# A change to a kernel

A Trainium2 kernel in Tile. Each change is traced through the code before it is run; then its result is given, and at the end why.

## The inputs

The reference program's inputs, by name, type and shape:

~~~text
x: float32 [2, 512, 64, 64]
L0_conv_W_q: float32 [512, 512]
L0_conv_b_q: float32 [512]
L0_conv_W_kv: float32 [512, 1024]
L0_conv_b_kv: float32 [1024]
L0_conv_temperature: float32 [8, 1, 1]
L0_conv_query_embedding: float32 [8, 1, 64]
L0_conv_learnable_tokens: float32 [8, 64, 9]
L0_conv_learnable_bias: float32 [8, 1, 9]
L0_conv_W_sr: float32 [512, 512]
L0_conv_b_sr: float32 [512]
L0_conv_ln_g: float32 [512]
L0_conv_ln_b: float32 [512]
L0_conv_W_proj: float32 [512, 512]
L0_conv_b_proj: float32 [512]
L1_conv_w_q: float32 [512, 512]
L1_conv_w_off1: float32 [64]
L1_conv_b_off1: float32 [64]
L1_conv_w_off2: float32 [2, 64]
L1_conv_w_kv: float32 [1024, 512]
L1_conv_w_out: float32 [512, 512]
L1_conv_b_out: float32 [512]
L2_conv_w1: float32 [32, 512]
L2_conv_b1: float32 [32]
L2_conv_w2: float32 [512, 32]
L2_conv_b2: float32 [512]
L3_conv_Wq: float32 [512, 512]
L3_conv_Wk: float32 [512, 512]
L3_conv_Wv: float32 [512, 512]
L3_conv_Wo: float32 [512, 512]
L3_conv_proj: float32 [256, 64]
~~~

## The kernel

This version passes the check below. Parts that the changes do not touch are left out, as marked.

~~~python
from contextlib import ExitStack
import concourse.bass as bass
import concourse.tile as tile
from concourse import mybir
from concourse._compat import with_exitstack
F32 = mybir.dt.float32
I32 = mybir.dt.int32
AF = mybir.ActivationFunctionType
ALU = mybir.AluOpType
AX = mybir.AxisListType
PSUM = bass.MemoryType.PSUM
P = 128
C = 512
KC = C // P
W = 64
N = W * W
TB = 512
NB = N // TB
NT = TB // P
# ... lines 20 to 30 stand in the diff
def bcast(ap, axis, n):
    a = ap.unsqueeze(axis)
    shape = list(a.shape)
    shape[axis] = n
    return a.to_broadcast(shape)
def in_turn(*gens):
    gens = list(gens)
    while gens:
        gens = [g for g in gens if next(g, gens) is not gens]
class General:
    risk = None
    def __init__(self, tc, cst, vec):
        self.tc, self.nc = tc, tc.nc
        self.cst, self.vec = cst, vec
        self.ident = cst[:, C_ID:C_ID + P]
        self.grp = cst[:, C_GRP:C_GRP + P]
        self.mean = cst[:, C_MEAN:C_MEAN + P]
        self.one = cst[:, C_ONE:C_ONE + P]
        self.e2 = cst[:, C_E2:C_E2 + 2]
        self.mhalf = cst[:, C_MH:C_MH + 16]
    def group_stats(self, X, sp, pp):
        nc = self.nc
        mv = sp.tile([P, KC, 2], F32, name="gn_mv")
        for kc in range(KC):
            st = sp.tile([P, NB, 6], F32, name="gn_st", bufs=2)
            for b in range(NB):
                nc.vector.bn_stats(st[:, b, :], X[:, kc, b * TB:(b + 1) * TB])
            nc.vector.bn_aggr(mv[:, kc, :], st.rearrange("p b s -> p (b s)"))
        ps = pp.tile([P, TB], F32, name="mm")
        nc.tensor.matmul(ps[:, :KC], self.grp, mv[:, :, 0], start=True, stop=True)
        nmean = sp.tile([P, KC], F32, name="gn_nmean")
        nc.scalar.mul(nmean, ps[:, :KC], -1.0)
        var = sp.tile([P, KC], F32, name="gn_var")
        nc.vector.tensor_tensor(var, mv[:, :, 0], nmean, ALU.add)
        nc.vector.tensor_tensor(var, var, var, ALU.mult)
        nc.vector.tensor_tensor(var, var, mv[:, :, 1], ALU.add)
        ps = pp.tile([P, TB], F32, name="mm")
        nc.tensor.matmul(ps[:, :KC], self.grp, var, start=True, stop=True)
        nc.vector.tensor_scalar(var, ps[:, :KC], 1e-5, None, ALU.add)
        rstd = sp.tile([P, KC], F32, name="gn_rstd")
        nc.gpsimd.tensor_tensor(rstd, var, self.mhalf[:, :KC], ALU.pow)
        return nmean, rstd, mv
    def scale_rows(self, w, rstd):
        for kc in range(KC):
            self.nc.vector.tensor_scalar(w[:, kc], w[:, kc], rstd[:, kc:kc + 1], None, ALU.mult)
    def shift_bias(self, dst, w, nmean, pp, add=None):
        nc = self.nc
        oc_n = dst.shape[1]
        ps = pp.tile([P, TB], F32, name="mm")
        for oc in range(oc_n):
            for kc in range(KC):
                nc.tensor.matmul(ps[:, oc:oc + 1], w[:, kc, oc * P:(oc + 1) * P],
                                 nmean[:, kc:kc + 1], start=(kc == 0), stop=(kc == KC - 1))
        if add is None:
            nc.vector.tensor_copy(dst, ps[:, :oc_n])
        else:
            nc.vector.tensor_tensor(dst, ps[:, :oc_n], add, ALU.add)
    def shift_row(self, dst, w, nmean, pp):
        nc = self.nc
        ps = pp.tile([P, TB], F32, name="mm")
        for kc in range(KC):
            nc.tensor.matmul(ps, nmean[:, kc:kc + 1].to_broadcast([P, P]), w[:, kc, :],
                             start=(kc == 0), stop=(kc == KC - 1))
        nc.vector.tensor_copy(dst, ps)
    def project(self, ps, w, X, blk):
        for kc in range(KC):
            self.nc.tensor.matmul(ps, w[:, kc, :], X[:, kc, blk * TB:(blk + 1) * TB],
                                  start=(kc == 0), stop=(kc == KC - 1))
    def head_norm(self, out, raw, sq, sp, pp):
        nc = self.nc
        n = raw.free_size() // P
        ps = pp.tile([P, TB], F32, name="mm")
        for t in range(n):
            nc.tensor.matmul(ps[:, 2 * t:2 * t + 2], sq[:, t * P:(t + 1) * P], self.e2,
                             start=True, stop=True)
        rn = sp.tile([P, 2 * NT], F32, name="hn_rn", bufs=2)
        nc.vector.tensor_scalar(rn[:, :2 * n], ps[:, :2 * n], 1e-24, None, ALU.max)
        nc.gpsimd.tensor_tensor(rn[:, :2 * n], rn[:, :2 * n], self.mhalf[:, :2 * n], ALU.pow)
        re = sp.tile([P, 2 * NT, HD], F32, name="hn_re", bufs=1)
        nc.vector.tensor_copy(re[:, :2 * n], bcast(rn[:, :2 * n], 2, HD))
        ps = pp.tile([P, TB], F32, name="mm")
        for t in range(n):
            nc.tensor.transpose(ps[:, t * P:(t + 1) * P],
                                re[:, 2 * t:2 * t + 2].rearrange("p h c -> p (h c)"), self.ident)
        src = ps[:, :n * P]
        if len(out.shape) == 3:
            src = src.rearrange("p (y x) -> p y x", x=W)
            raw = raw.rearrange("p (y x) -> p y x", x=W)
        nc.vector.tensor_tensor(out, raw, src, ALU.mult)
    def scores(self, pS, q, keys, h):
        lo = h * HD
        for t in range(NT):
            self.nc.tensor.matmul(pS[:, t, :], q[lo:lo + HD, t * P:(t + 1) * P],
                                  keys[lo:lo + HD, :], start=True, stop=True)
    def weighted(self, psO, prob, vals, h, sp, pp):
# ... lines 126 to 130 left out
            ps = pp.tile([P, TB], F32, name="mm")
# ... lines 132 to 141 left out
    def layer0(self, X, Y, sp_scale, tokT, d):
        tc, nc, vec = self.tc, self.nc, self.vec
        with tc.tile_pool(name="l0", bufs=1) as sp:
            xs = sp.tile([P, KC, NK], F32, name="xs")
            with tc.tile_pool(name="l0a", bufs=1) as wp, \
                    tc.tile_pool(name="l0p", bufs=4, space=PSUM) as pp:
                w = wp.tile([P, KC, C], F32, name="w_sr")
                nc.sync.dma_start(w, d["W_sr"].rearrange("(kc p) o -> p kc o", p=P))
                nmean, rstd, _ = self.group_stats(X, sp, pp)
                self.pooled_tokens(X, xs, w, nmean, rstd, wp, pp)
            with tc.tile_pool(name="l0b", bufs=2) as wp, \
                    tc.tile_pool(name="l0s", bufs=2, space=PSUM) as pps, \
                    tc.tile_pool(name="l0m", bufs=3, space=PSUM) as pp, \
                    tc.tile_pool(name="l0o", bufs=1, space=PSUM) as ppo:
# ... lines 156 to 165 left out
            with tc.tile_pool(name="l0c", bufs=1) as wp, \
                    tc.tile_pool(name="l0q", bufs=4, space=PSUM) as pp:
# ... lines 168 to 173 left out
                        ps = pp.tile([P, TB], F32, name="mm")
# ... lines 175 to 181 left out
    def pooled_tokens(self, X, xs, w, nmean, rstd, wp, pp):
        nc, vec = self.nc, self.vec
        self.scale_rows(w, rstd)
        bias = wp.tile([P, KC], F32, name="b_sr")
        self.shift_bias(bias, w, nmean, pp, vec[:, V_BSR:V_BSR + KC])
        for blk in range(NB):
            for oc in range(KC):
                ps = pp.tile([P, TB], F32, name="mm")
# ... lines 190 to 195 left out
                dst = xs[:, oc, blk * 32:(blk + 1) * 32]
# ... lines 197 to 199 left out
        ps = pp.tile([P, TB], F32, name="mm")
        for kc in range(KC):
# ... lines 202 to 204 left out
        sq = wp.tile([P, KC, NK], F32, name="ln_sq")
        nc.scalar.activation(sq, xs, AF.Square)
        ps = pp.tile([P, TB], F32, name="mm")
# ... lines 208 to 214 left out
        ps = pp.tile([P, TB], F32, name="mm")
# ... lines 216 to 219 left out
        for kc in range(KC):
            nc.vector.tensor_scalar(xs[:, kc], xs[:, kc], vec[:, V_LNG + kc:V_LNG + kc + 1],
                                    vec[:, V_LNB + kc:V_LNB + kc + 1], ALU.mult, ALU.add)
    def local_chunk(self, X, Y, cc, xs, nmean, rstd, sp_scale, tokT, taps, d, wp, pps, pp, ppo):
        nc, vec = self.nc, self.vec
        c0 = cc * P
        own, halo, made = {}, {}, {}
        def setup():
            w3 = wp.tile([P, 3, KC, P], F32, name="w3")
# ... lines 229 to 231 left out
            wk, wv = w3[:, 1], w3[:, 2]
            bk = vec[:, V_BK + cc:V_BK + cc + 1]
            ps = pp.tile([P, TB], F32, name="mm")
# ... lines 235 to 239 left out
            ksq = wp.tile([P, TB], F32, name="sq", bufs=1)
# ... lines 241 to 245 left out
            ps = pp.tile([P, TB], F32, name="mm")
# ... lines 247 to 250 left out
            nc.scalar.activation(vraw[:, :NK], ps[:, :NK], AF.Identity,
                                 bias=vec[:, V_BK + KC + cc:V_BK + KC + cc + 1])
            yield
            vp = wp.tile([P, 2, P], F32, name="vp")
            ps = pp.tile([P, TB], F32, name="mm")
# ... lines 256 to 264 left out
            ps = pp.tile([P, TB], F32, name="mm")
# ... lines 266 to 273 left out
        def projected(i, blk):
            ps = pp.tile([P, TB], F32, name="mm")
# ... lines 276 to 278 left out
            sq = wp.tile([P, TB], F32, name="sq", bufs=1)
            nc.scalar.activation(sq, ps, AF.Square, bias=own["b3"][:, i:i + 1])
            return raw, sq
        def keys(blk):
# ... lines 283 to 285 left out
            raw, sq = projected(1, blk)
            yield
            ps = pp.tile([P, TB], F32, name="mm")
# ... lines 289 to 304 left out
        def prepare(blk):
            if blk == 0:
                yield from setup()
                yield from keys(0)
            if blk + 1 < NB:
                yield from keys(blk + 1)
            kx = halo[blk][0]
            raw, sq = projected(0, blk)
            yield
            qn = wp.tile([P, TB], F32, name="qn", bufs=1)
            self.head_norm(qn, raw, sq, wp, pp)
            qs = wp.tile([P, TB], F32, name="qs")
            nc.vector.tensor_scalar(qs, qn, vec[:, V_QE + cc:V_QE + cc + 1],
                                    sp_scale[:, cc:cc + 1], ALU.add, ALU.mult)
            yield
            ps = pp.tile([P, TB], F32, name="mm")
            nc.tensor.matmul(ps[:18, :], tokT[:, cc, :], qn, start=True, stop=True)
            lt = wp.tile([18, TB], F32, name="lt")
            nc.scalar.activation(lt, ps[:18, :], AF.Identity,
                                 bias=vec[:18, V_LB + cc:V_LB + cc + 1])
            ps = pp.tile([P, TB], F32, name="mm")
            for k in range(9):
                dy, dx = divmod(k, 3)
                pr = wp.tile([P, TB], F32, name="prod", bufs=3)
                nc.vector.tensor_tensor(
                    pr.rearrange("p (y x) -> p y x", x=W),
                    qs.rearrange("p (y x) -> p y x", x=W),
                    kx[:, dy:dy + 8, dx:dx + W], ALU.mult)
                nc.tensor.matmul(ps[:18, :], self.cst[:, C_TAP + 8 - k:C_TAP + 26 - k], pr,
                                 start=(k == 0), stop=(k == 8))
                if k % 3 == 2:
                    yield
            loc = wp.tile([18, TB], F32, name="loc", tag="prod", bufs=3)
            nc.scalar.copy(loc, ps[:18, :])
            ps = pp.tile([P, TB], F32, name="mm")
            for t in range(NT):
                nc.tensor.transpose(ps[:, t * 18:(t + 1) * 18], loc[:, t * P:(t + 1) * P],
                                    self.ident[:18, :18])
            locT = wp.tile([P, NT, 18], F32, name="locT")
            nc.scalar.copy(locT, ps[:, :NT * 18].rearrange("p (t k) -> p t k", k=18))
            made[blk] = qs, lt, locT
            yield
# ... lines 347 to 349 left out
            psO = ppo.tile([P, TB], F32, name="psO")
            for h in range(2):
                pS = pps.tile([P, NT, NK], F32, name="pS")
# ... lines 353 to 375 left out
            ps = pp.tile([P, TB], F32, name="mm")
# ... lines 377 to 380 left out
            acc = wp.tile([P, TB], F32, name="acc", bufs=1)
            for k in range(9):
                dy, dx = divmod(k, 3)
                ps = pp.tile([P, TB], F32, name="mm")
# ... lines 385 to 396 left out
    def layer1(self, X, Y, d):
        tc, nc, vec = self.tc, self.nc, self.vec
        wkv = Y[:, 0, :].rearrange("p (kc o) -> p kc o", kc=KC)
        wo = Y[:, 1, :KC * C].rearrange("p (kc o) -> p kc o", kc=KC)
        nc.sync.dma_start(wkv, d["w_kv1"].rearrange("(kc p) o -> p kc o", p=P))
        nc.sync.dma_start(wo, d["w_out1"].rearrange("(kc p) o -> p kc o", p=P))
        with tc.tile_pool(name="l1", bufs=1) as sp:
# ... lines 404 to 408 left out
            with tc.tile_pool(name="l1f", bufs=1) as fp:
                feats = fp.tile([P, KC, NK], F32, name="feats")
                with tc.tile_pool(name="l1a", bufs=1) as wp, \
                        tc.tile_pool(name="l1p", bufs=3, space=PSUM) as pp, \
                        tc.tile_pool(name="l1k", bufs=1, space=PSUM) as ppk:
# ... lines 414 to 420 left out
                with tc.tile_pool(name="l1q", bufs=4, space=PSUM) as pp:
                    for oc in range(KC):
                        ps = pp.tile([P, TB], F32, name="mm")
# ... lines 424 to 429 left out
                        ps = pp.tile([P, TB], F32, name="mm")
# ... lines 431 to 435 left out
            with tc.tile_pool(name="l1b", bufs=2) as wp, \
                    tc.tile_pool(name="l1s", bufs=2, space=PSUM) as pps, \
                    tc.tile_pool(name="l1m", bufs=3, space=PSUM) as pp, \
                    tc.tile_pool(name="l1o", bufs=1, space=PSUM) as ppo:
# ... lines 440 to 442 left out
                        ps = pp.tile([P, TB], F32, name="mm")
# ... lines 444 to 447 left out
                        psO = ppo.tile([P, TB], F32, name="psO")
                        for h in range(2):
                            pS = pps.tile([P, NT, NK], F32, name="pS")
# ... lines 451 to 465 left out
    def add_projected(self, X, w, att, blk, pp, bias=None):
        nc = self.nc
        for oc in range(KC):
            ps = pp.tile([P, TB], F32, name="mm")
            for kc in range(KC):
                nc.tensor.matmul(ps, w[:, kc, oc * P:(oc + 1) * P], att[:, kc, :],
                                 start=(kc == 0), stop=(kc == KC - 1))
            xx = X[:, oc, blk * TB:(blk + 1) * TB]
            if bias is None:
                nc.vector.tensor_tensor(xx, xx, ps, ALU.add)
            else:
                nc.vector.scalar_tensor_tensor(xx, ps, bias[:, oc:oc + 1], xx, ALU.add, ALU.add)
    def sample_grid(self, X, wq, bq, grid, wp, pp):
        nc, vec = self.nc, self.vec
# ... lines 480 to 486 left out
        for cc in range(KC):
            ps = pp.tile([P, TB], F32, name="mm")
# ... lines 489 to 496 left out
                ps = pp.tile([P, TB], F32, name="mm")
# ... lines 498 to 509 left out
        nc.scalar.activation(hatx, hatx, AF.Abs, bias=xneg)
        nc.scalar.activation(hatx, hatx, AF.Relu, scale=-1.0, bias=1.0)
# ... lines 512 to 514 left out
        row = wp.tile([P, C], F32, name="q_row")
        self.shift_row(row, wq, nmean, pp)
        acc = ppk.tile([P, KC, TB], F32, name="acc")
        n_t = N // P
        for t in range(n_t):
            ps = pp.tile([P, TB], F32, name="mm")
# ... lines 521 to 536 left out
    def layer2(self, X, Y, d):
        tc, nc, vec = self.tc, self.nc, self.vec
        with tc.tile_pool(name="l2", bufs=1) as sp:
# ... lines 540 to 543 left out
            with tc.tile_pool(name="l2p", bufs=2, space=PSUM) as pp:
                c0, d0, wts = self.pool_weights(X, w1, w2, sp, pp)
            with tc.tile_pool(name="l2a", bufs=8, space=PSUM) as ppa:
# ... lines 547 to 549 left out
        nc, vec = self.nc, self.vec
        nmean, rstd, mv = self.group_stats(X, sp, pp)
        gap = sp.tile([P, KC], F32, name="gap")
        nc.vector.tensor_tensor(gap, mv[:, :, 0], nmean, ALU.add)
        nc.vector.tensor_tensor(gap, gap, rstd, ALU.mult)
        ps = pp.tile([P, TB], F32, name="mm")
        for kc in range(KC):
# ... lines 557 to 560 left out
        ps = pp.tile([P, TB], F32, name="mm")
# ... lines 562 to 625 left out
                    acc = ppa.tile([P, TB], F32, name="acc")
# ... lines 627 to 632 left out
    def layer3(self, X, Y, d, dst, after_keys):
        tc, nc, vec = self.tc, self.nc, self.vec
        load = lambda w, name: nc.sync.dma_start(w, d[name].rearrange("(kc p) o -> p kc o", p=P))
        with tc.tile_pool(name="l3", bufs=1) as sp:
            proj = sp.tile([P, NK], F32, name="proj")
            nc.sync.dma_start(proj, d["proj"])
            nc.vector.tensor_scalar(proj, proj, HD ** -0.25, None, ALU.mult)
            e2h = sp.tile([P, 2], F32, name="e2h")
            nc.vector.tensor_scalar(e2h, self.e2, 0.5 * HD ** -0.5, None, ALU.mult)
            ctxm = sp.tile([P, 2, NH, HD], F32, name="ctxm")
            ksum = sp.tile([P, NH, NK], F32, name="ksum")
            with tc.tile_pool(name="l3w", bufs=2) as ww:
                wk = ww.tile([P, KC, C], F32, name="w3")
                load(wk, "Wk3")
                wv = ww.tile([P, KC, C], F32, name="w3")
                load(wv, "Wv3")
                with tc.tile_pool(name="l3a", bufs=1) as wp:
                    diag = wp.tile([P, N // P, NH], F32, name="diag")
                    with tc.tile_pool(name="l3p", bufs=2, space=PSUM) as pps, \
                            tc.tile_pool(name="l3q", bufs=4, space=PSUM) as pp:
                        nmean, rstd, _ = self.group_stats(X, sp, pp)
                        self.feature_keys(X, Y, wk, nmean, rstd, proj, e2h, diag, wp, pps, pp)
                        wq = ww.tile([P, KC, C], F32, name="w3")
                        load(wq, "Wq3")
                        self.context(X, Y, wv, nmean, rstd, proj, diag, ctxm, ksum, wp, pps, pp)
                        wo = ww.tile([P, KC, C], F32, name="w3")
                        load(wo, "Wo3")
                if after_keys:
                    after_keys()
                with tc.tile_pool(name="l3b", bufs=2) as wp, \
                        tc.tile_pool(name="l3s", bufs=2, space=PSUM) as pps, \
                        tc.tile_pool(name="l3m", bufs=3, space=PSUM) as pp, \
                        tc.tile_pool(name="l3o", bufs=1, space=PSUM) as ppo:
                    self.feature_queries(X, wq, wo, nmean, rstd, proj, e2h, ctxm, ksum, dst, wp,
                                         pps, pp, ppo)
    def feature_keys(self, X, Y, wk, nmean, rstd, proj, e2h, diag, wp, pps, pp):
        nc = self.nc
        self.scale_rows(wk, rstd)
        bk = wp.tile([P, KC], F32, name="bk3")
        self.shift_bias(bk, wk, nmean, pp)
        top = wp.tile([P, NH, NB], F32, name="top")
        for blk in range(NB):
            for cc in range(KC):
                ps = pp.tile([P, TB], F32, name="mm")
# ... lines 677 to 681 left out
                for h in range(2):
                    pS = pps.tile([P, NT, NK], F32, name="pS")
                    self.scores(pS, k, proj, h)
                    nc.vector.tensor_reduce(top[:, 2 * cc + h, blk:blk + 1], pS, AX.XY, ALU.max)
        t8 = wp.tile([P, NH], F32, name="top8")
        nc.vector.tensor_reduce(t8, top, AX.X, ALU.max)
        ps = pp.tile([P, TB], F32, name="mm")
        nc.tensor.transpose(ps[:NH, :P], t8, self.ident)
        m8 = wp.tile([NH, 1], F32, name="m8")
        nc.vector.tensor_reduce(m8, ps[:NH, :P], AX.X, ALU.max)
        ps = pp.tile([P, TB], F32, name="mm")
# ... lines 693 to 696 left out
    def half_norms(self, dst, k, e2h, wp, pp):
        nc = self.nc
        sq = wp.tile([P, TB], F32, name="sq", bufs=2)
        nc.gpsimd.tensor_tensor(sq, k, k, ALU.mult)
        ps = pp.tile([P, TB], F32, name="mm")
# ... lines 702 to 705 left out
    def context(self, X, Y, wv, nmean, rstd, proj, diag, ctxm, ksum, wp, pps, pp):
        nc = self.nc
        self.scale_rows(wv, rstd)
        row = wp.tile([P, C], F32, name="v_row")
        self.shift_row(row, wv, nmean, pp)
        acc = wp.tile([HD + 1, NH, NK], F32, name="ctx")
        for blk in range(NB):
            va = wp.tile([P, NT, NH, HD + 1], F32, name="va", bufs=2)
            nc.gpsimd.memset(va[:, :, :, HD:], 1.0)
            for t in range(NT):
                lo = blk * TB + t * P
                ps = pp.tile([P, TB], F32, name="mm")
# ... lines 718 to 722 left out
            for g in range(NH):
                pS = pps.tile([P, NT, NK], F32, name="pS")
                self.scores(pS, Y[:, g // 2, blk * TB:(blk + 1) * TB], proj, g % 2)
                kf = wp.tile([P, NT, NK], F32, name="kf", bufs=2)
                for t in range(NT):
                    nc.scalar.activation(kf[:, t, :], pS[:, t, :], AF.Exp,
                                         bias=diag[:, blk * NT + t, g:g + 1])
                nc.vector.tensor_scalar(kf, kf, 1e-4, None, ALU.add)
                ps = pp.tile([P, TB], F32, name="mm")
# ... lines 732 to 739 left out
            ps = pp.tile([P, TB], F32, name="mm")
# ... lines 741 to 745 left out
            ps = pp.tile([P, TB], F32, name="mm")
# ... lines 747 to 750 left out
    def feature_queries(self, X, wq, wo, nmean, rstd, proj, e2h, ctxm, ksum, dst, wp, pps, pp, ppo):
        nc = self.nc
        self.scale_rows(wq, rstd)
        bq = wp.tile([P, KC], F32, name="bq3", bufs=1)
        self.shift_bias(bq, wq, nmean, pp)
        for blk in range(NB):
            att = wp.tile([P, KC, TB], F32, name="att", bufs=1)
            for cc in range(KC):
                ps = pp.tile([P, TB], F32, name="mm")
# ... lines 760 to 764 left out
                psO = ppo.tile([P, TB], F32, name="psO")
                for h in range(2):
                    g = 2 * cc + h
                    pS = pps.tile([P, NT, NK], F32, name="pS")
# ... lines 769 to 772 left out
                    qf = wp.tile([P, NT, NK], F32, name="qf")
# ... lines 774 to 787 left out
            lo = blk * TB
            nc.sync.dma_start(dst[:, :, lo:lo + TB], X[:, :, lo:lo + TB])
    def softplus(self, sp):
# ... lines 791 to 793 left out
        with self.tc.tile_pool(name="spl", bufs=1) as tp:
# ... lines 795 to 808 left out
class Net(General):
    def layer1(self, X, Y, d):
        tc, nc, vec = self.tc, self.nc, self.vec
        with tc.tile_pool(name="l1", bufs=1) as sp:
            wq = sp.tile([P, KC, C], F32, name="wq1")
            nc.sync.dma_start(wq, d["w_q1"].rearrange("(kc p) o -> p kc o", p=P))
            wkv = sp.tile([P, KC, 2 * C], F32, name="wkv1")
            nc.sync.dma_start(wkv, d["w_kv1"].rearrange("(kc p) o -> p kc o", p=P))
            bq = sp.tile([P, KC], F32, name="bq1")
            feats = sp.tile([P, KC, NK], F32, name="feats")
            with tc.tile_pool(name="l1a", bufs=1) as wp, \
                    tc.tile_pool(name="l1p", bufs=4, space=PSUM) as pp, \
                    tc.tile_pool(name="l1k", bufs=1, space=PSUM) as ppk:
                grid = wp.tile([P, 2, NK], F32, name="grid")
                nc.sync.dma_start(grid, d["grid"])
                nmean, rstd, _ = self.group_stats(X, sp, pp)
                self.scale_rows(wq, rstd)
                self.shift_bias(bq, wq, nmean, pp)
                ycoord, hatx = self.sample_grid(X, wq, bq, grid, wp, pp)
                self.query_and_sample(X, Y, wq, bq, ycoord, hatx, feats, wp, pp, ppk)
            with tc.tile_pool(name="l1c", bufs=1) as late:
                keys = late.tile([P, KC, NK], F32, name="keys")
                vals = late.tile([P, 2, C], F32, name="vals")
                with tc.tile_pool(name="l1q", bufs=4, space=PSUM) as pp:
                    for oc in range(KC):
                        ps = pp.tile([P, TB], F32, name="mm")
# ... lines 835 to 838 left out
                    for t in range(2):
                        ps = pp.tile([P, TB], F32, name="mm")
                        for kc in range(KC):
                            nc.tensor.matmul(ps, feats[:, kc, t * P:(t + 1) * P], wkv[:, kc, C:],
                                             start=(kc == 0), stop=(kc == KC - 1))
                        nc.vector.tensor_copy(vals[:, t, :], ps)
                    self.product_bound(Y, keys, sp, pp)
                with tc.tile_pool(name="l1b", bufs=2) as wp, \
                        tc.tile_pool(name="l1s", bufs=5, space=PSUM) as pp, \
                        tc.tile_pool(name="l1o", bufs=2, space=PSUM) as ppo, \
                        tc.tile_pool(name="l1d", bufs=1, space=PSUM) as ppd:
                    wo = wp.tile([P, KC, C], F32, name="wo1", bufs=1)
                    nc.sync.dma_start(wo, d["w_out1"].rearrange("(kc p) o -> p kc o", p=P))
                    steps = [(blk, cc) for blk in range(NB) for cc in range(KC)]
                    probs = {}
                    for i in range(len(steps) + 2):
                        if i < len(steps):
                            blk, cc = steps[i]
                            probs[i] = self.exponentials(Y[:, cc, blk * TB:(blk + 1) * TB],
                                                         keys[:, cc, :], wp, pp)
                        if 1 <= i <= len(steps):
                            blk, cc = steps[i - 1]
                            self.attended(Y[:, cc, blk * TB:(blk + 1) * TB], probs.pop(i - 1),
                                          vals[:, :, cc * P:(cc + 1) * P], wp, ppo, ppd)
                        if i >= 2 and steps[i - 2][1] == KC - 1:
                            blk = steps[i - 2][0]
                            self.add_projected(X, wo, Y[:, :, blk * TB:(blk + 1) * TB], blk, pp,
                                               vec[:, V_BOUT:V_BOUT + KC])
    def query_and_sample(self, X, Y, wq, bq, ycoord, hatx, feats, wp, pp, ppk):
        nc = self.nc
        acc = ppk.tile([P, KC, TB], F32, name="acc")
        n_t = N // P
        yneg = wp.tile([P, n_t], F32, name="yneg")
        nc.vector.tensor_scalar(yneg, self.cst[:, C_Y:C_Y + n_t], -1.0, None, ALU.mult)
        nc.vector.tensor_scalar(hatx, hatx, -1.0, None, ALU.mult)
        def query(blk):
            for cc in range(KC):
                ps = pp.tile([P, TB], F32, name="mm")
                self.project(ps, wq[:, :, cc * P:(cc + 1) * P], X, blk)
                nc.scalar.activation(Y[:, cc, blk * TB:(blk + 1) * TB], ps, AF.Identity,
                                     bias=bq[:, cc:cc + 1])
        query(0)
        for blk in range(NB):
            if blk + 1 < NB:
                query(blk + 1)
            for t in range(blk * NT, (blk + 1) * NT):
                wt = wp.tile([P, NH, NK], F32, name="wt", bufs=2)
                nc.scalar.activation(wt, ycoord, AF.Abs, bias=yneg[:, t:t + 1])
                nc.vector.tensor_scalar(wt, wt, -1.0, 0.0, ALU.add, ALU.min)
                nc.vector.tensor_tensor(wt, wt, hatx, ALU.mult)
                ps = pp.tile([P, TB], F32, name="mm")
                for cc in range(KC):
                    nc.tensor.transpose(ps[:, cc * P:(cc + 1) * P], Y[:, cc, t * P:(t + 1) * P],
                                        self.ident)
                q = wp.tile([P, C], F32, name="q_tok", bufs=2)
                nc.scalar.copy(q, ps)
                for g in range(NH):
                    cc, lo = g // 2, (g % 2) * HD
                    nc.tensor.matmul(acc[lo:lo + HD, cc, :NK], q[:, g * HD:(g + 1) * HD],
                                     wt[:, g, :], start=(t == 0), stop=(t == n_t - 1))
        nc.vector.tensor_copy(feats, acc[:, :, :NK])
    def product_bound(self, q, keys, sp, pp):
        nc = self.nc
        top = sp.tile([P, KC, 2], F32, name="top_qk")
        nc.vector.tensor_reduce(top[:, :, 0], q, AX.X, ALU.max, apply_absolute_value=True)
        nc.vector.tensor_reduce(top[:, :, 1], keys, AX.X, ALU.max, apply_absolute_value=True)
        nc.vector.tensor_tensor(top[:, :, 0], top[:, :, 0], top[:, :, 1], ALU.mult)
        ps = pp.tile([P, TB], F32, name="mm")
        nc.tensor.matmul(ps[:2, :KC], self.e2, top[:, :, 0], start=True, stop=True)
        self.at_most(ps[:2, :KC])
# ... lines 909 to 915 stand in the diff
        prob = [[wp.tile([P, TB], F32, name="prob", bufs=8) for _ in range(2)] for _ in range(2)]
        for j in range(2):
            pS = [pp.tile([P, TB], F32, name="mm") for _ in range(2)]
            for h in range(2):
                nc.tensor.matmul(pS[h], keys[h * HD:(h + 1) * HD, j * P:(j + 1) * P],
                                 q[h * HD:(h + 1) * HD, :], start=True, stop=True)
            for h in range(2):
                nc.scalar.activation(prob[h][j], pS[h], AF.Exp)
        total = [wp.tile([P, TB], F32, name="total", bufs=4) for _ in range(2)]
        for h in range(2):
            nc.gpsimd.tensor_tensor(total[h], prob[h][0], prob[h][1], ALU.add)
        return prob, total
    def attended(self, out, made, vals, wp, ppo, ppd):
        nc = self.nc
        prob, total = made
        psO = ppo.tile([P, TB], F32, name="psO")
        for j in range(2):
            for h in range(2):
                nc.tensor.matmul(psO[h * HD:(h + 1) * HD, :], vals[:, j, h * HD:(h + 1) * HD],
                                 prob[h][j], start=(j == 0), stop=(j == 1))
        psD = ppd.tile([P, TB], F32, name="psD")
        for h in range(2):
            nc.tensor.matmul(psD[h * HD:(h + 1) * HD, :], self.one[:, :HD], total[h], start=True,
                             stop=True)
# ... lines 940 to 945 stand in the diff
            top = sp.tile([P, 1], F32, name="top_risk")
            nc.vector.tensor_reduce(top, self.risk, AX.X, ALU.max)
            ps = pp.tile([P, TB], F32, name="mm")
            nc.tensor.transpose(ps[:1, :P], top, self.ident)
            nc.vector.tensor_reduce(top[:1, :], ps[:1, :P], AX.X, ALU.max)
        nc.vector.tensor_scalar(top[:1, :], top[:1, :], limit, None, ALU.is_gt)
        whole = sp.tile([1, 1], I32, name="whole_risk")
        nc.vector.tensor_copy(whole, top[:1, :])
        return nc.values_load(whole[0:1, 0:1])
@with_exitstack
def tile_net(ctx: ExitStack, tc: tile.TileContext, d, out, layers=4, batches=2, limit=LIMIT):
    nc = tc.nc
    cp = ctx.enter_context(tc.tile_pool(name="const", bufs=1))
    cst = cp.tile([P, C_N], F32, name="cst")
    nc.sync.dma_start(cst, d["cst"])
    vec = cp.tile([P, V_N], F32, name="vec")
    nc.sync.dma_start(vec, d["vec"])
    tokT = cp.tile([P, KC, 18], F32, name="tokT")
    nc.sync.dma_start(tokT, d["tok"])
    sp_scale = General(tc, cst, vec).softplus(cp)
    net = Net(tc, cst, vec)
    net.risk, net.risks = cp.tile([P, RISKS], F32, name="risk"), 0
    nc.vector.memset(net.risk, 0.0)
    whole_net(tc, net, d, out, sp_scale, tokT, layers, batches)
    with tc.If(net.risky(cp, limit) > 0):
        whole_net(tc, General(tc, cst, vec), d, out, sp_scale, tokT, layers, batches)
@with_exitstack
def whole_net(ctx: ExitStack, tc: tile.TileContext, net, d, out, sp_scale, tokT, layers, batches):
    nc = tc.nc
    bp = ctx.enter_context(tc.tile_pool(name="images", bufs=1))
    big = [bp.tile([P, KC, N], F32, name=f"big{i}") for i in range(2)]
    def load(X, b):
        src = d["x"][b].rearrange("(kc p) h w -> p kc (h w)", p=P)
        for kc in range(KC):
            nc.sync.dma_start(X[:, kc, :], src[:, kc, :])
    load(big[0], 0)
    for b in range(batches):
        X, Y = big[b % 2], big[(b + 1) % 2]
        dst = out[b].rearrange("(kc p) h w -> p kc (h w)", p=P)
        net.layer0(X, Y, sp_scale, tokT, d)
        if layers > 1:
            net.layer1(X, Y, d)
        if layers > 2:
            net.layer2(X, Y, d)
        if layers > 3:
            net.layer3(X, Y, d, dst, (lambda: load(Y, b + 1)) if b + 1 < batches else None)
        else:
            for kc in range(KC):
                nc.sync.dma_start(dst[:, kc, :], X[:, kc, :])
            if b + 1 < batches:
                load(Y, b + 1)
def arrays_of(i):
    import numpy as np
    f = np.float32
    p = np.arange(P)
    cst = np.zeros((P, C_N), f)
    cst[:, C_ID:C_ID + P] = np.eye(P)
    cst[:, C_GRP:C_GRP + P] = (p[:, None] // 16 == p[None, :] // 16) / 16
    cst[:, C_MEAN:C_MEAN + P] = 1 / 512
    cst[:, C_ONE:C_ONE + P] = 1
    cst[:, C_E2:C_E2 + 2] = p[:, None] // HD == np.arange(2)
    cst[:HD, C_TAP + 8] = 1
    cst[HD:, C_TAP + 17] = 1
# ... lines 1009 to 1014 stand in the diff
        return v.reshape(-1, P).T
    vec = np.zeros((P, V_N), f)
    b_kv = a["L0_conv_b_kv"]
    vec[:, V_BQ:V_BQ + 4] = cols(a["L0_conv_b_q"])
    vec[:, V_BK:V_BK + 8] = cols(b_kv)
    vec[:, V_BSR:V_BSR + 4] = cols(a["L0_conv_b_sr"])
    vec[:, V_LNG:V_LNG + 4] = cols(a["L0_conv_ln_g"])
    vec[:, V_LNB:V_LNB + 4] = cols(a["L0_conv_ln_b"])
    vec[:, V_QE:V_QE + 4] = cols(a["L0_conv_query_embedding"])
    vec[:, V_TEMP:V_TEMP + 4] = cols(np.repeat(a["L0_conv_temperature"].reshape(-1), HD))
    vec[:, V_WOFF] = np.tile(a["L1_conv_w_off1"], 2)
    vec[:, V_BOFF] = np.tile(a["L1_conv_b_off1"], 2)
    vec[:, V_BOUT:V_BOUT + 4] = cols(a["L1_conv_b_out"])
    vec[:, V_B2:V_B2 + 4] = cols(a["L2_conv_b2"])
    vec[:32, V_B1] = a["L2_conv_b1"]
    vec[:18, V_LB:V_LB + 4] = a["L0_conv_learnable_bias"].reshape(KC, 18).T
    vec[:, V_WOFF2:V_WOFF2 + 2] = np.tile(a["L1_conv_w_off2"].T, (2, 1))
    taps = (np.arange(18)[:, None, None]
            == 9 * (p[None, None, :] // HD) + np.arange(9)[None, :, None]).astype(f)
    tok = np.zeros((P, KC, 18), f)
    t = a["L0_conv_learnable_tokens"].reshape(KC, 2, HD, 9).transpose(1, 2, 0, 3)
    tok[:HD, :, :9] = t[0]
    tok[HD:, :, 9:] = t[1]
    arrays = {
        "x": a["x"], "cst": cst, "grid": np.broadcast_to(g, (P, 2, NK)).astype(f),
        "vec": vec, "tok": tok,
        "taps": taps, "bproj_row": a["L0_conv_b_proj"][None, :],
        "W_q": a["L0_conv_W_q"], "W_kv": a["L0_conv_W_kv"], "W_sr": a["L0_conv_W_sr"],
        "W_proj": a["L0_conv_W_proj"],
        "w_q1": a["L1_conv_w_q"].T, "w_kv1": a["L1_conv_w_kv"].T, "w_out1": a["L1_conv_w_out"].T,
        "w1": a["L2_conv_w1"].T, "w2": a["L2_conv_w2"].T,
        "Wq3": a["L3_conv_Wq"], "Wk3": a["L3_conv_Wk"], "Wv3": a["L3_conv_Wv"],
        "Wo3": a["L3_conv_Wo"], "proj": np.tile(a["L3_conv_proj"].T, (2, 1)),
    }
    return {f"in_{k}": np.ascontiguousarray(v) for k, v in arrays.items()}
def build(arrays, layers=4, batches=2, limit=LIMIT):
    import concourse.bacc as bacc
    nc = bacc.Bacc("TRN2", target_bir_lowering=False, num_devices=1)
    d = {k[3:]: nc.dram_tensor(k, v.shape, mybir.dt.from_np(v.dtype), kind="ExternalInput").ap()
         for k, v in arrays.items()}
    out = nc.dram_tensor("out", (2, C, W, W), F32, kind="ExternalOutput").ap()
# ... lines 1056 to 1058 left out
def kernel(**inputs):
    from concourse.bass_utils import run_bass_kernel_spmd
# ... lines 1061 to 1063 left out
~~~

## The check

Each version is built for the chip and then run in the instruction-level simulator with its race detector on. The run must end, and the outputs must be finite and agree with the reference within bounds. A version can fail by a data race, a semaphore race, a deadlock, NaN or inf, wrong values, a read of memory that it has not written, or a refusal by the build. The simulator fills memory that was never written with NaN and refuses most reads of bytes that still belong to an earlier tile. Tile gives a tile its slot at its first write; tiles of one tag take their slots in the order in which the code first writes them, while other ready work may be reordered; a deadlock over slots is found when the kernel is built.

## Change 1, to the kernel above

~~~diff
--- before.py
+++ after.py
@@ -20,11 +20,11 @@
 NH = 8
 HD = 64
 NK = 256
-LIMIT = 40.0
+LIMIT = 30.0
 RISKS = 16
-C_ID, C_GRP, C_MEAN, C_ONE, C_E2, C_TAP, C_Y, C_X, C_MH = (
-    0, 128, 256, 384, 512, 514, 540, 572, 573)
-C_N = 589
+C_ID, C_GRP, C_MEAN, C_ONE, C_E2, C_TAP, C_Y, C_X, C_MH, C_ROW = (
+    0, 128, 256, 384, 512, 514, 540, 572, 573, 589)
+C_N = 717
 V_BQ, V_BK, V_BSR, V_LNG, V_LNB, V_QE, V_TEMP = 0, 4, 12, 16, 20, 24, 28
 V_WOFF, V_BOFF, V_BOUT, V_B2, V_B1, V_LB, V_WOFF2 = 32, 33, 34, 38, 42, 43, 47
 V_N = 49
@@ -909,7 +909,9 @@
     def at_most(self, bounds):
         nc = self.nc
         n = bounds.shape[0]
-        nc.vector.tensor_reduce(self.risk[:n, self.risks:self.risks + 1], bounds, AX.X, ALU.max)
+        nc.vector.tensor_reduce(self.risk[:n, self.risks:self.risks + 1], bounds,
+                                (AX.X, AX.XY, AX.XYZ)[len(bounds.shape) - 2], ALU.max,
+                                apply_absolute_value=True)
         self.risks += 1
     def exponentials(self, q, keys, wp, pp):
         nc = self.nc
@@ -940,6 +942,281 @@
         r = wp.tile([P, TB], F32, name="recip")
         nc.vector.reciprocal(r, psD)
         nc.vector.tensor_tensor(out, psO, r, ALU.mult)
+    def layer3(self, X, Y, d, dst, after_keys):
+        tc, nc, vec = self.tc, self.nc, self.vec
+        load = lambda w, name: nc.sync.dma_start(w, d[name].rearrange("(kc p) o -> p kc o", p=P))
+        with tc.tile_pool(name="l3", bufs=1) as sp:
+            proj = sp.tile([P, NK], F32, name="proj")
+            nc.sync.dma_start(proj, d["proj"])
+            nc.vector.tensor_scalar(proj, proj, HD ** -0.25, None, ALU.mult)
+            e2h = sp.tile([P, 32], F32, name="e2h")
+            nc.vector.memset(e2h, 0.0)
+            nc.vector.tensor_scalar(e2h[:, :2], self.e2, 0.5 * HD ** -0.5, None, ALU.mult)
+            ctxm = sp.tile([P, 2, NH, HD], F32, name="ctxm")
+            ksum = sp.tile([P, 2, NH], F32, name="ksum")
+            ends = sp.tile([P, 2, P], F32, name="ends")
+            with tc.tile_pool(name="l3w", bufs=2) as ww:
+                wk = ww.tile([P, KC, C], F32, name="w3")
+                load(wk, "Wk3")
+                wv = ww.tile([P, KC, C], F32, name="w3")
+                load(wv, "Wv3")
+                with tc.tile_pool(name="l3a", bufs=2) as wp, \
+                        tc.tile_pool(name="l3p", bufs=8, space=PSUM) as pp:
+                    nmean, rstd, mv = self.group_stats(X, sp, pp)
+                    self.key_context(X, Y, wk, wv, nmean, rstd, mv, proj, e2h, ctxm, ksum, wp, pp)
+                    self.context_ends(ctxm, ksum, ends, wp, pp)
+                if after_keys:
+                    after_keys()
+                wq = ww.tile([P, KC, C], F32, name="w3")
+                load(wq, "Wq3")
+                wo = ww.tile([P, KC, C], F32, name="w3")
+                load(wo, "Wo3")
+                with tc.tile_pool(name="l3b", bufs=2) as wp, \
+                        tc.tile_pool(name="l3m", bufs=5, space=PSUM) as pp, \
+                        tc.tile_pool(name="l3o", bufs=2, space=PSUM) as ppo, \
+                        tc.tile_pool(name="l3d", bufs=1, space=PSUM) as ppd:
+                    self.query_outputs(X, wq, wo, nmean, rstd, proj, e2h, ctxm, ksum, ends, dst,
+                                       wp, pp, ppo, ppd)
+    def projected_squares(self, X, w, bias, blk, out, sqs, wp, pp):
+        nc = self.nc
+        for cc in range(KC):
+            ps = pp.tile([P, TB], F32, name="mm")
+            self.project(ps, w[:, :, cc * P:(cc + 1) * P], X, blk)
+            k = out[:, cc, :]
+            nc.scalar.activation(k, ps, AF.Identity, bias=bias[:, cc:cc + 1])
+            sq = wp.tile([P, TB], F32, name="sq", bufs=4)
+            nc.gpsimd.tensor_tensor(sq, k, k, ALU.mult)
+            sqs.append(sq)
+            yield
+    def half_norm_columns(self, sqs, e2h, wp, pp):
+        nc = self.nc
+        ps = pp.tile([P, TB], F32, name="mm")
+        for cc in range(KC):
+            nc.tensor.matmul(ps[32 * cc:32 * cc + 32, :], e2h, sqs[cc], start=True, stop=True)
+        rows = sqs[0]
+        nc.scalar.copy(rows, ps)
+        ps = pp.tile([P, TB], F32, name="mm")
+        for t in range(NT):
+            nc.tensor.transpose(ps[:, t * P:(t + 1) * P], rows[:, t * P:(t + 1) * P], self.ident)
+        return ps.rearrange("p (t c r) -> p t c r", t=NT, r=32)[:, :, :, :2]
+    def token_scores(self, k, proj, pp):
+        nc = self.nc
+        pS = [[], []]
+        for i in range(2):
+            for h in range(2):
+                pS[h].append(pp.tile([P, 2, NK], F32, name="mm"))
+            for t in range(2):
+                for h in range(2):
+                    lo = h * HD
+                    tok = (2 * i + t) * P
+                    nc.tensor.matmul(pS[h][i][:, t, :], k[lo:lo + HD, tok:tok + P],
+                                     proj[lo:lo + HD, :], start=True, stop=True)
+        return pS
+    def key_context(self, X, Y, wk, wv, nmean, rstd, mv, proj, e2h, ctxm, ksum, wp, pp):
+        nc = self.nc
+        lent = [Y[:, i // 2, i % 2 * 4 * TB:(i % 2 + 1) * 4 * TB] for i in range(8)]
+        self.scale_rows(wk, rstd)
+        self.scale_rows(wv, rstd)
+        bk = wp.tile([P, KC], F32, name="bk3", bufs=1)
+        self.shift_bias(bk, wk, nmean, pp)
+        row = wp.tile([P, C], F32, name="v_row", bufs=1)
+        self.shift_row(row, wv, nmean, pp)
+        gap = wp.tile([P, KC], F32, name="gap3", bufs=1)
+        nc.vector.tensor_tensor(gap, mv[:, :, 0], nmean, ALU.add)
+        vmean = wp.tile([P, C], F32, name="v_mean", bufs=1)
+        self.shift_row(vmean, wv, gap, pp)
+        top = wp.tile([P, NH, 2 * NB], F32, name="top", bufs=1)
+        acc = wp.tile([P, KC, NK], F32, name="ctx_acc", bufs=1)
+        asum = wp.tile([P, 2, NK], F32, name="ctx_sum", bufs=1)
+        made = {}
+        def prepare(blk):
+            ks, sqs = wp.tile([P, KC, TB], F32, name="k"), []
+            yield from self.projected_squares(X, wk, bk, blk, ks, sqs, wp, pp)
+            cols = self.half_norm_columns(sqs, e2h, wp, pp)
+            ed = wp.tile([P, NT, NH], F32, name="ed")
+            nc.scalar.activation(ed.rearrange("p t (c h) -> p t c h", h=2), cols, AF.Exp,
+                                 scale=-1.0)
+            va = lent[blk % 2].rearrange("p (t h c) -> p t h c", t=NT, h=NH)
+            for t in range(NT):
+                yield
+                lo = blk * TB + t * P
+                ps = pp.tile([P, TB], F32, name="mm")
+                for kc in range(KC):
+                    nc.tensor.matmul(ps, X[:, kc, lo:lo + P], wv[:, kc, :], start=(kc == 0),
+                                     stop=(kc == KC - 1))
+                v = va[:, t].rearrange("p h c -> p (h c)")
+                nc.vector.tensor_tensor(v, ps, row, ALU.add)
+                nc.gpsimd.tensor_tensor(va[:, t], va[:, t], bcast(ed[:, t, :], 2, HD), ALU.mult)
+            made[blk] = ks, ed, va
+            yield
+        def contract(blk):
+            ks, ed, va = made.pop(blk)
+            kf = {}
+            for cc in range(KC):
+                pS = self.token_scores(ks[:, cc], proj, pp)
+                for h in range(2):
+                    f = lent[2 + cc]
+                    f = f[:, h * 2 * TB:(h + 1) * 2 * TB].rearrange("p (t m) -> p t m", t=NT)
+                    kf[2 * cc + h] = f
+                    for i in range(2):
+                        nc.vector.tensor_reduce(
+                            top[:, 2 * cc + h, 2 * blk + i:2 * blk + i + 1], pS[h][i], AX.XY,
+                            ALU.max)
+                        nc.scalar.activation(f[:, 2 * i:2 * i + 2, :], pS[h][i], AF.Exp)
+                yield
+                ps = pp.tile([P, TB], F32, name="mm")
+                for t in range(NT):
+                    for h in range(2):
+                        nc.tensor.matmul(ps[h * HD:(h + 1) * HD, :NK], va[:, t, 2 * cc + h, :],
+                                         kf[2 * cc + h][:, t, :], start=(t == 0),
+                                         stop=(t == NT - 1))
+                if blk == 0:
+                    nc.vector.tensor_copy(acc[:, cc, :], ps[:, :NK])
+                else:
+                    nc.vector.tensor_tensor(acc[:, cc, :], acc[:, cc, :], ps[:, :NK], ALU.add)
+                if cc % 2:
+                    ps = pp.tile([P, TB], F32, name="mm")
+                    for t in range(NT):
+                        for i in range(4):
+                            g = 2 * cc - 2 + i
+                            nc.tensor.matmul(ps[32 * i:32 * i + 1, :NK], ed[:, t, g:g + 1],
+                                             kf[g][:, t, :], start=(t == 0), stop=(t == NT - 1))
+                    for i in range(4):
+                        dst = asum[32 * i:32 * i + 1, cc // 2, :]
+                        if blk == 0:
+                            nc.vector.tensor_copy(dst, ps[32 * i:32 * i + 1, :NK])
+                        else:
+                            nc.vector.tensor_tensor(dst, dst, ps[32 * i:32 * i + 1, :NK], ALU.add)
+                yield
+        in_turn(prepare(0))
+        for blk in range(NB):
+            in_turn(contract(blk), *([prepare(blk + 1)] if blk + 1 < NB else []))
+        t8 = wp.tile([P, NH], F32, name="top8", bufs=1)
+        nc.vector.tensor_reduce(t8, top, AX.X, ALU.max)
+        ps = pp.tile([P, TB], F32, name="mm")
+        nc.tensor.transpose(ps[:NH, :P], t8, self.ident)
+        m8 = wp.tile([NH, 1], F32, name="m8", bufs=1)
+        nc.vector.tensor_reduce(m8, ps[:NH, :P], AX.X, ALU.max)
+        ps = pp.tile([P, TB], F32, name="mm")
+        nc.tensor.matmul(ps[:, :NH], m8.to_broadcast([NH, P]), self.ident[:NH, :NH], start=True,
+                         stop=True)
+        self.at_most(ps[:, :NH])
+        lost = wp.tile([P, NH], F32, name="lost", bufs=1)
+        nc.scalar.activation(lost, ps[:, :NH], AF.Exp)
+        nc.vector.tensor_scalar(lost, lost, 1e-4 * N, None, ALU.mult)
+        lv = wp.tile([P, NH, HD], F32, name="lost_v", bufs=1)
+        nc.vector.tensor_tensor(lv, vmean.rearrange("p (h c) -> p h c", c=HD), bcast(lost, 2, HD),
+                                ALU.mult)
+        for j in range(2):
+            ps = pp.tile([P, TB], F32, name="mm")
+            for cc in range(KC):
+                nc.tensor.transpose(ps[:, cc * P:(cc + 1) * P], acc[:, cc, j * P:(j + 1) * P],
+                                    self.ident)
+            nc.vector.tensor_tensor(ctxm[:, j], ps.rearrange("p (h c) -> p h c", c=HD), lv,
+                                    ALU.add)
+            ps = pp.tile([P, TB], F32, name="mm")
+            for i in range(4):
+                for u in range(2):
+                    nc.tensor.matmul(ps[:, 4 * u + i:4 * u + i + 1],
+                                     asum[32 * i:32 * i + 1, u, j * P:(j + 1) * P],
+                                     self.one[32 * i:32 * i + 1, :1], start=True, stop=True)
+            nc.vector.tensor_tensor(ksum[:, j, :], ps[:, :NH], lost, ALU.add)
+    def context_ends(self, ctxm, ksum, ends, wp, pp):
+        nc = self.nc
+        for i, src in enumerate((ctxm, bcast(ksum, 3, HD))):
+            ps = pp.tile([P, TB], F32, name="mm")
+            for j in range(2):
+                nc.tensor.matmul(ps, self.one, src[:, j], start=(j == 0),
+                                 stop=(j == 1))
+            for cc in range(KC):
+                q = slice(32 * cc, 32 * cc + 32)
+                nc.vector.scalar_tensor_tensor(ends[q, i, :], ps[q, cc * P:(cc + 1) * P], 1e-4,
+                                               self.cst[q, C_ROW:C_ROW + P], ALU.mult, ALU.mult)
+    def query_outputs(self, X, wq, wo, nmean, rstd, proj, e2h, ctxm, ksum, ends, dst, wp, pp, ppo,
+                      ppd):
+        nc = self.nc
+        self.scale_rows(wq, rstd)
+        bq = wp.tile([P, KC], F32, name="bq3", bufs=1)
+        self.shift_bias(bq, wq, nmean, pp)
+        tops = wp.tile([P, N // P, NH], F32, name="tops", bufs=1)
+        lost = wp.tile([P, N // P, NH], F32, name="losts", bufs=1)
+        wide = [wp.tile([P, NT, P], F32, name=f"wide{i}", bufs=1) for i in range(2)]
+        for w in wide:
+            nc.gpsimd.memset(w, 0.0)
+        made = {}
+        def prepare(blk):
+            qs, sqs = wp.tile([P, KC, TB], F32, name="q"), []
+            ts = slice(blk * NT, (blk + 1) * NT)
+            for _ in self.projected_squares(X, wq, bq, blk, qs, sqs, wp, pp):
+                yield
+                cc = len(sqs) - 1
+                pS = self.token_scores(qs[:, cc], proj, pp)
+                for h in range(2):
+                    for i in range(2):
+                        lo = blk * NT + 2 * i
+                        nc.vector.tensor_reduce(tops[:, lo:lo + 2, 2 * cc + h:2 * cc + h + 1],
+                                                pS[h][i], AX.X, ALU.max)
+                yield
+            cols = self.half_norm_columns(sqs, e2h, wp, pp)
+            nc.vector.tensor_tensor(lost[:, ts].rearrange("p t (c h) -> p t c h", h=2), cols,
+                                    tops[:, ts].rearrange("p t (c h) -> p t c h", h=2), ALU.add)
+            w = wide[blk % 2]
+            nc.scalar.activation(w.rearrange("p t (c r) -> p t c r", r=32)[:, :, :, :2],
+                                 lost[:, ts].rearrange("p t (c h) -> p t c h", h=2), AF.Exp)
+            yield
+            ps = pp.tile([P, TB], F32, name="mm")
+            for t in range(NT):
+                nc.tensor.transpose(ps[:, t * P:(t + 1) * P], w[:, t, :], self.ident)
+            rows = wp.tile([P, TB], F32, name="lost_rows")
+            nc.scalar.copy(rows, ps)
+            made[blk] = qs, rows
+            yield
+        def attend(blk):
+            qs, rows = made.pop(blk)
+            made_f = {}
+            for i in range(KC + 1):
+                if i < KC:
+                    made_f[i] = self.query_features(qs[:, i], proj, wp, pp)
+                    yield
+                if i:
+                    cc = i - 1
+                    f = made_f.pop(cc)
+                    psD = ppd.tile([P, TB], F32, name="psD")
+                    psO = ppo.tile([P, TB], F32, name="psO")
+                    r2 = slice(32 * cc, 32 * cc + 2)
+                    nc.tensor.matmul(psD, ends[r2, 1, :], rows[r2, :], start=True, stop=False)
+                    nc.tensor.matmul(psO, ends[r2, 0, :], rows[r2, :], start=True, stop=False)
+                    for ps, src in ((psD, bcast(ksum, 3, HD)), (psO, ctxm)):
+                        for j in range(2):
+                            for h in range(2):
+                                nc.tensor.matmul(ps[h * HD:(h + 1) * HD, :],
+                                                 src[:, j, 2 * cc + h, :], f[h][j], start=False,
+                                                 stop=(j == 1), skip_group_check=True)
+                    r = wp.tile([P, TB], F32, name="recip", bufs=1)
+                    nc.vector.reciprocal(r, psD)
+                    nc.vector.tensor_tensor(qs[:, cc, :], psO, r, ALU.mult)
+                    yield
+            self.add_projected(X, wo, qs, blk, pp)
+            lo = blk * TB
+            nc.sync.dma_start(dst[:, :, lo:lo + TB], X[:, :, lo:lo + TB])
+            yield
+        in_turn(prepare(0))
+        for blk in range(NB):
+            in_turn(attend(blk), *([prepare(blk + 1)] if blk + 1 < NB else []))
+        self.at_most(tops)
+        self.at_most(lost)
+    def query_features(self, q, proj, wp, pp):
+        nc = self.nc
+        f = [[wp.tile([P, TB], F32, name="qf", bufs=8) for _ in range(2)] for _ in range(2)]
+        for j in range(2):
+            pS = [pp.tile([P, TB], F32, name="mm") for _ in range(2)]
+            for h in range(2):
+                lo = h * HD
+                nc.tensor.matmul(pS[h], proj[lo:lo + HD, j * P:(j + 1) * P], q[lo:lo + HD, :],
+                                 start=True, stop=True)
+            for h in range(2):
+                nc.scalar.activation(f[h][j], pS[h], AF.Exp)
+        return f
     def risky(self, sp, limit):
         nc = self.nc
         with self.tc.tile_pool(name="risk", bufs=1, space=PSUM) as pp:
@@ -1009,6 +1286,7 @@
     cst[:, C_Y:C_Y + 32] = 2 * np.arange(32) + p[:, None] // W
     cst[:, C_X] = p % W
     cst[:, C_MH:C_MH + 16] = -0.5
+    cst[:, C_ROW:C_ROW + P] = p[:, None] % 32 == p[None, :] // HD
     g = np.stack(np.meshgrid(np.arange(16), np.arange(16), indexing="ij")).reshape(1, 2, NK)
     a = {k: np.asarray(v) for k, v in i.items()}
     def cols(v):
~~~

### Trace

1. Hunks, in order.
- Constants: LIMIT 40 to 30; C_ROW = 589; cst widens to 717 columns.
- `at_most`: axis chosen by rank, absolute value added; writes `risk[:n, risks]`.
- `Net.layer3`: SBUF pools l3, l3w, l3a, l3b; PSUM pools l3p (8), then l3m/l3o/l3d (5+2+1); wq and wo load after `after_keys`.
- `projected_squares`, `half_norm_columns`, `token_scores`: tags mm and sq (bufs=4).
- `key_context`: Y lent as scratch; tags k, ed, top, ctx_acc, ctx_sum, lost, lost_v.
- `context_ends`: writes `ends` from `ctxm` and a broadcast `ksum`.
- `query_outputs`, `query_features`: tags q, tops, losts, wide0/1, lost_rows, qf (bufs=8), recip, psD, psO.
- `arrays_of`: fills C_ROW, 128 columns, 589..716.

2. SBUF per partition, key phase. Images: 2 × 4 × 4096 × 4 = 131072. Const: cst 2868, vec 196, tokT 288, small tiles, about 3600. l3: proj 1024, e2h 128, ctxm 4096, ksum 64, ends 1024, group statistics about 500, together about 6900. l3w: 2 × 8192 = 16384. l3a: k 16384, sq 8192, v_row 2048, v_mean 2048, top 512, ctx_acc 4096, ctx_sum 2048, lost_v 2048, ed 256, small about 200, together about 37800. Sum about 195800, far below about 208 KiB (212992).

3. SBUF, query phase. The fixed part is 131072 + 3600 + 6900 + 16384 = 157956. l3b: q 16384, sq 8192, tops 1024, losts 1024, wide 4096, lost_rows 4096, qf 16384, recip 2048, bq3 32 = 53280. Sum 211236, leaving 1756 bytes under 212992. The `softplus` tiles in `cp` are left out, and the usable figure is only approximate. It fits on the printed lines, narrowly. PSUM is 8 banks in each phase, each tile 2 KiB, `[P, 2, NK]` included.

4. Risk columns. Per batch: one in `product_bound`, one in `key_context`, two in `query_outputs`. Two batches give 8 of RISKS = 16. `tops` has rank 3, so AX.XY yields [P, 1].

5. Lent Y. `lent[i]` is `Y[:, i // 2, i % 2 * 2048 : ...]`, 2048 columns each. va uses lent[0] and lent[1] as 4 × 8 × 64. f uses lent[2..5], each half as 4 × 256. The ranges are disjoint, and `load(Y, b + 1)` is traced after them on the same tile, so Tile orders it.

6. Slots of mm, key phase. Each `contract` turn takes four pS tiles, whose readers follow in the same turn. Each `prepare` turn reads its own ps before yielding. Nothing is held over a yield, so 8 slots suffice. In the query phase `token_scores` needs four of five slots; the earlier holders are released by readers that do not wait on those matmuls. sq: four live tiles, four slots; `rows = sqs[0]` is released after the transposes. qf: `made_f[i]` and `made_f[i-1]` make eight live, and `made_f[i-1]` is consumed before i+1 is traced. No cycle arises.

7. Unwritten reads. `top[:, 2cc+h, 2blk+i]` covers 8 × 16. `half_norm_columns` writes all four quadrants with M = 32, since e2h is zero past column 2. `asum` is written and read only on partitions 0, 32, 64, 96. `ends[q, i, :]` covers all partitions. `wide` is zeroed by memset before its exp writes. Every read has a writer.

8. Interleaved groups. In `contract`, groups h = 0, 1 share a bank on partitions 0–63 and 64–127. The sums use partitions 32i, one quadrant each. The Trainium skill, "PSUM — Partial Sum Buffer", states that groups in different quadrants of one bank are independent, so each `start=(t == 0)` clears only its own bits. For psD and psO, one start matmul covers all 128 partitions and the later ones add where the bits are set.

9. Row tiles in `token_scores` and `query_features`. h = 0 reads partitions 0–63 and h = 1 reads 64–127, which are different row tiles. They write `pS[h][i]` or `pS[h]`, separate live tiles and so separate banks. This one is closed by `pS[h].append(pp.tile(...))`.

10. Row tiles in the ksum step. One tile is taken, `ps = pp.tile([P, TB], F32, name="mm")`, and then:
`nc.tensor.matmul(ps[:, 4 * u + i:4 * u + i + 1], asum[32 * i:32 * i + 1, u, j * P:(j + 1) * P], self.one[32 * i:32 * i + 1, :1], start=True, stop=True)`.
With j = 0: i = 0 writes columns 0 and 4 from partition 0; i = 1 writes columns 1 and 5 from partition 32; i = 2 writes 2 and 6 from partition 64; i = 3 writes 3 and 7 from partition 96. K = 1 each time, so the row tiles are (0,0), (32,0), (64,0), (96,0). M = 128, so every matmul writes all four quadrants of the same bank. Does anything separate i = 0, u = 1 from i = 1, u = 0? The columns are disjoint, so no data dependency links them. No other engine touches `ps` until the `tensor_tensor` into `ksum` after all eight. Tile gives two TensorE instructions queue order only. The Trainium skill, "TensorE: Matmul & The Clock Gate", shows matmuls on distinct row groups running concurrently, starting about 4 ns apart. The PSUM page states that different row tiles may not access one bank at the same time and that software must synchronise them. No line does, so three unordered row-tile changes occur in one bank per j.

11. A similar place comes later. In `attend`, `matmul(psD, ends[r2, 1, :], rows[r2, :])` uses row tile 32cc with K = 2. After the psO start, full 128-row matmuls write psD. Those occupy all row groups, including 32cc, so overlap is less evident. It is later than step 10 in any case.

12. Operand legality. `bcast(ksum, 3, HD)[:, j]` is a [P, 8, 64] moving operand with step 0, and `src[:, j, g, :]` a step-0 stationary one; each keeps its partitions in dim 0. In `context_ends` the `scalar_tensor_tensor` has one PSUM input and one SBUF input on the same quadrant q. GpSimd touches only SBUF (`sq`, `va`, `wide`). On a builder refusal of step-0 moving operands the Trainium skill does not say.

13. Values. `vmean` is `gap` times the scaled wv, the token mean of v, and `lost` is 1e-4 · N · exp(max), which matches the 1e-4 added per key token. `ends` row h of quadrant cc is masked by `p % 32 == col // HD` to head 2cc+h, and `rows` holds exp(norm + max) at partition 32cc+h. The column order 4u+i equals g = 2cc−2+i for cc = 1 (0..3) and cc = 3 (4..7). Large bounds route to the General path. The indexing agrees; the reference is not printed.

14. Weighing. A build refusal would come first, but space fits by the printed sum (step 3, thin margin) and no printed operand breaks a stated rule. Slots, unwritten reads and accumulation flags close. The fault that stays open is step 10: matmuls from four row tiles write one PSUM bank back to back with queue order alone, at the end of `key_context` in the first batch, on every schedule. The forecast is a PSUM bank conflict reported as a data race.

Verdict before the run: it fails with a data race (chance of passing: 17 in 100).

### Result

The version failed with a data race.

~~~text
PsumBankConflict: PSUM bank conflict (core 0): PE WRITE(mm_13499) and the earlier PE WRITE(mm_13499) both use PSUM bank 0, partitions 0-31, and nothing orders them: the earlier instruction is PE instruction #5439 and engine PE is only synchronized with PE instructions through #5432. PSUM collision: two Tensor Engine matmuls from different row tiles (stationary operands at SBUF partitions 0 and 32, tiling mode 32x128) write the same PSUM bank quadrant (partitions 0-127 and 0-127) without ordering. The PE array runs different row tiles of one tiling mode concurrently; on trn2 this is NRT error 1004 (PSUM_COLLISION) at 4 or more fp32 columns per matmul and silently wrong sums at 1-2 columns.
Prior Instruction I-13501 :  PE Matmult out=[dt.float32@mm_13499_set+4:[[512, 128], [1, 1]]] in=[dt.float32@cst_58_set+384:[[717, 1], [1, 1]], dt.float32@ctx_sum_11590_set+256:[[512, 1], [1, 128]]] start_tensor_calc=True stop_tensor_calc=True tile_size=(32, 128) tile_position=(0, 0) 
Current Instruction I-13502 :  PE Matmult out=[dt.float32@mm_13499_set+1:[[512, 128], [1, 1]]] in=[dt.float32@cst_58_set+23328:[[717, 1], [1, 1]], dt.float32@ctx_sum_11590_set+16384:[[512, 1], [1, 128]]] start_tensor_calc=True stop_tensor_calc=True tile_size=(32, 128) tile_position=(32, 0) 
~~~

## Trying a fix

Step 10 found this: I-13501 is `i = 0`, `u = 1`, writing column 4 of mm_13499 from partition 0; I-13502 is `i = 1`, `u = 0`, writing column 1 from partition 32. A repair must keep the `ksum` writes to one row tile, with `asum` zero between its four rows.

~~~diff
--- before.py
+++ after.py
@@ -1029,4 +1029,6 @@
         acc = wp.tile([P, KC, NK], F32, name="ctx_acc", bufs=1)
         asum = wp.tile([P, 2, NK], F32, name="ctx_sum", bufs=1)
+        nc.vector.memset(asum, 0.0)
+        pick = self.ident.rearrange("p (i r) -> p i r", r=32)[:, :, 0]
         made = {}
         def prepare(blk):
@@ -1116,9 +1118,7 @@
                                     ALU.add)
             ps = pp.tile([P, TB], F32, name="mm")
-            for i in range(4):
-                for u in range(2):
-                    nc.tensor.matmul(ps[:, 4 * u + i:4 * u + i + 1],
-                                     asum[32 * i:32 * i + 1, u, j * P:(j + 1) * P],
-                                     self.one[32 * i:32 * i + 1, :1], start=True, stop=True)
+            for u in range(2):
+                nc.tensor.matmul(ps[:, 4 * u:4 * u + 4], asum[:, u, j * P:(j + 1) * P], pick,
+                                 start=True, stop=True)
             nc.vector.tensor_tensor(ksum[:, j, :], ps[:, :NH], lost, ALU.add)
     def context_ends(self, ctxm, ksum, ends, wp, pp):
~~~

Both matmuls per `j` now span all 128 rows, so no second row tile writes the bank. Column `i` of `pick` is one only at partition `32 * i`, which gives the same eight sums; the memset keeps NaN out of the other rows. No tile or slot is added. The query phase has not yet run: `psD` and `psO` mix a 32-row start with full-height matmuls, which may show a second fault, but most signs favour a pass. Chance of passing: 80 in 100.

The patched version stopped with an error in the simulator.

~~~text
RuntimeError: Attempt to read from psum tensor psD_13753 but that data is in the middle of an accumulation group. 
~~~

### A second try, on top of the first

The first fault is gone: the run now reaches `attend` in the query phase, and a fault it hid shows. The message names a read of psD_13753 inside an open accumulation group; the reader printed there is `nc.vector.reciprocal(r, psD)`. The group is opened by `matmul(psD, ends[r2, 1, :], ...)` over 128 partitions with `stop=False`. The closers cover 64 partitions each, `ps[h * HD:(h + 1) * HD, :]`, and carry `skip_group_check=True`, so likely none of their stops closes the group that was opened. `psO` is built alike and read next. A repair can open and close each group on one region: a start per half `h`, taken from that half's 64 columns of `ends`, followed by its two `j` matmuls. That needs no skip flag, so the check applies in full to both tiles.

~~~diff
--- before.py
+++ after.py
@@ -1185,12 +1185,14 @@
                     psO = ppo.tile([P, TB], F32, name="psO")
                     r2 = slice(32 * cc, 32 * cc + 2)
-                    nc.tensor.matmul(psD, ends[r2, 1, :], rows[r2, :], start=True, stop=False)
-                    nc.tensor.matmul(psO, ends[r2, 0, :], rows[r2, :], start=True, stop=False)
-                    for ps, src in ((psD, bcast(ksum, 3, HD)), (psO, ctxm)):
+                    for e, ps, src in ((1, psD, bcast(ksum, 3, HD)), (0, psO, ctxm)):
+                        for h in range(2):
+                            nc.tensor.matmul(ps[h * HD:(h + 1) * HD, :],
+                                             ends[r2, e, h * HD:(h + 1) * HD], rows[r2, :],
+                                             start=True, stop=False)
                         for j in range(2):
                             for h in range(2):
                                 nc.tensor.matmul(ps[h * HD:(h + 1) * HD, :],
                                                  src[:, j, 2 * cc + h, :], f[h][j], start=False,
-                                                 stop=(j == 1), skip_group_check=True)
+                                                 stop=(j == 1))
                     r = wp.tile([P, TB], F32, name="recip", bufs=1)
                     nc.vector.reciprocal(r, psD)
~~~

Each half now has one start, one middle and one stop on the same 64 partitions and 512 columns. The halves lie in different quadrants, so neither start clears the other's bits, as in `attended`, which interleaves its halves the same way. The sums and the slots stay as they were. The new risk is the 2-row, 64-column tile at row `32 * cc`, and values beyond this read are untested; a pass is likelier than not. Chance of passing: 77 in 100.

The patched version passed the check.

The run confirms both hunks together: the `ksum` writes keep to one row tile, and each half's group in `psD` and `psO` closes where it opened; this version was not run on a chip. The first hunk cures the first fault. One row tile was not the only repair, as the first try has it: a PSUM tile for each row tile would also keep the rule. The second hunk leaves the sums as they were and meets the simulator's bookkeeping of groups; it removes no fault shown to exist on a chip. It gives up the shared start: four start matmuls per `cc` instead of two. Whether the region or the skip flag left the group open was not tested apart.

## Why change 1 failed

The rule that decides the first fault is the PSUM page's: different row tiles may not access one bank at the same time, and software must keep them apart. Disjoint columns do not help, and queue order is not enough. Nothing protected these lines before, since the change brought them in. On a chip, matmuls of one column each give silently wrong sums.

The second fault has another rule: the simulator refuses an engine's read of PSUM data that is, as the message puts it, in the middle of an accumulation group. `attended` keeps to this, since each half starts and stops on its own 64 partitions. The psD and psO groups started on 128 partitions and stopped by halves under a skip flag. The flags already gave the right order of overwrite and add, and hardware allows a synchronised read of a partial sum, so this stop came from the group bookkeeping and shows no wrong sum on a chip.

The trace in hindsight. Step 10 decided the first fault: its question about i = 0, u = 1 against i = 1, u = 0 is the pair in the first message. Step 8 is right on what the psD and psO matmuls add, but does not ask where those groups stop, and step 14's claim that the accumulation flags close did not hold in the run after the first patch. Step 6 misstates one count: only every other `contract` turn takes four pS tiles, and the turns between take one or two `mm` tiles, also read before the yield, so its conclusion stands. The sums 53280, 211236 and 1756 recount as written.

The first run got past the build, which settles the thin SBUF margin of step 3, the slot counts of step 6 and the builder doubt over step-0 operands in step 12. The place in step 11 ran in the patched version with its start split by halves, and no bank conflict was reported there; the first message limits the rule to row tiles of one tiling mode. Step 3 rested on the left-out `softplus` tiles, and step 13 on an unprinted reference, with which the patched version agreed.

To carry over. When a change adds matmuls with a small contraction whose operands start at partitions 0, 32, 64 or 96, list for each PSUM tile the start partitions of the matmuls that write it. Two different row tiles of one tiling mode writing one bank and quadrant need separate PSUM tiles or an explicit ordering, even when their columns are disjoint. Then, for the simulator, check that each accumulation group is closed before an engine reads its tile; stopping it on the same partitions and columns on which it started, without the skip flag, passed here.
